# A change to a kernel

A Trainium2 kernel in raw Bass. Each change is traced through the code before it is run; then its result is given, and at the end why.

## The inputs

From the reference program:

~~~python
kernel_name = 'mk_hybrid_d2_jaxref_r8_120c12'
~~~

The reference program's inputs, by name, type and shape:

~~~text
L0_attn_a_x: float32 [16, 256, 128]
L0_attn_a_conv1_w: float32 [512, 1, 5]
L0_attn_a_conv1_b: float32 [512]
L0_attn_a_conv2_w: float32 [128, 4, 5]
L0_attn_a_conv2_b: float32 [128]
L0_attn_a_ln0_g: float32 [128]
L0_attn_a_ln0_b: float32 [128]
L0_attn_a_Wq: float32 [4, 128, 128]
L0_attn_a_bq: float32 [4, 128]
L0_attn_a_Wk: float32 [4, 128, 128]
L0_attn_a_bk: float32 [4, 128]
L0_attn_a_Wv: float32 [4, 128, 128]
L0_attn_a_bv: float32 [4, 128]
L0_attn_a_lnA_g: float32 [4, 128]
L0_attn_a_lnA_b: float32 [4, 128]
L0_attn_a_W1: float32 [128, 512]
L0_attn_a_b1: float32 [512]
L0_attn_a_W2: float32 [512, 128]
L0_attn_a_b2: float32 [128]
L0_attn_a_ln2_g: float32 [128]
L0_attn_a_ln2_b: float32 [128]
L0_attn_b_w_qkv: float32 [384, 128]
L0_attn_b_w_proj: float32 [128, 128]
L0_ffn_router_w: float32 [8, 128]
L0_ffn_router_b: float32 [8]
L0_ffn_expert_w: float32 [8, 128, 128]
L0_ffn_expert_b: float32 [8, 128]
L1_attn_a_Wqkv: float32 [128, 384]
L1_attn_a_bqkv: float32 [384]
L1_attn_a_Wo: float32 [128, 128]
L1_attn_a_bo: float32 [128]
L1_attn_b_Wqkv: float32 [384, 128]
L1_attn_b_bqkv: float32 [384]
L1_attn_b_Wo: float32 [128, 128]
L1_attn_b_bo: float32 [128]
L1_attn_b_wq: float32 [8]
L1_attn_b_wk: float32 [8]
L1_ffn_gamma: float32 [128]
L1_ffn_beta: float32 [128]
L1_ffn_Wr: float32 [128, 8]
L1_ffn_br: float32 [8]
L1_ffn_W1: float32 [8, 128, 512]
L1_ffn_b1: float32 [8, 512]
L1_ffn_W2: float32 [8, 512, 128]
L1_ffn_b2: float32 [8, 128]
~~~

## The kernel

This version passes the check below. Parts that the changes do not touch are left out, as marked.

~~~python
from collections import namedtuple
from contextlib import ExitStack
import numpy as np
import concourse.bass as bass
from concourse import mybir
F32 = mybir.dt.float32
BF16 = mybir.dt.bfloat16
U32 = mybir.dt.uint32
I32 = mybir.dt.int32
ALU = mybir.AluOpType
ACT = mybir.ActivationFunctionType
AX = mybir.AxisListType
P = 128
B = 16
N = 256
NT = N // P
C = 128
NH = 16
HD = C // NH
RW = 32
L = 4
TAPS = 5
PAD = TAPS // 2
MULT = 4
FF = 512
FJ = FF // P
E = 8
# ... lines 28 to 41 stand in the diff
def semaphores(nc, ctx, prefix, names):
    sems = {n: nc.alloc_semaphore(f"{prefix}_{n}") for n in names.split()}
    def clear():
        nc.clear_and_free_semaphores(list(sems.values()))
        nc.all_engine_barrier()
    ctx.callback(clear)
    return sems
def finished(eng, sem, n):
    if isinstance(n, int) and n < 0:
        return
    eng.wait_ge(sem, n + 1)
def held(eng, sem, n, tick):
    if isinstance(n, int) and n < 0:
        return
    finished(eng, sem, n)
    eng.sem_inc(tick, 1)
def turn(nc, out, in_, ident):
    return nc.tensor.matmul(out, lhsT=in_, rhs=ident, start=True, stop=True, is_transpose=True)
# ... lines 60 to 63 left out
def conv_phase(nc, g):
    U = 2
    steps = B // U
    M2 = N // 2
# ... lines 68 to 70 left out
    NG = C // GC
    SH = TAPS + 1
    KR = SH * GC + 1
    QG = P // RW
    SETS = NG // QG
    RING = 3
    with ExitStack() as ctx:
        s = semaphores(nc, ctx, "cv", "x_first x_rest w later zero w1 w2 stats1 mv1 ve1 nm1 rstd1 shift1 out1 rt rT kept im0 im1 im2 "
                                      "c1 gl cy ys yt stats2 mv2 ve2 rstd2 out2 unt h")
        def sb(name, shape, dt=F32):
            return ctx.enter_context(nc.sbuf_tensor("cv_" + name, shape, dt))
# ... lines 82 to 84 left out
        w1 = sb("w1", [P, NG, P])
        v2 = sb("v2", [P, NG * 3 * NT])
        m2 = sb("m2", [P, GC])
        w2 = sb("w2", [P, NG, 3, RW])
        wr = sb("wr", [P, NG, RW])
# ... lines 90 to 99 left out
        ys = sb("ys", [P, SETS, U, M2])
# ... lines 101 to 104 left out
        HT, ident, PS = g["HT"], g["ident"], g["PS"]
# ... lines 106 to 115 left out
        first = 16 * (len(weights) + len(g["first_loads"]))
# ... lines 117 to 121 left out
        def _(sp):
            xd = g["x_dram"].rearrange("b (m p) c -> m b p c", p=NT)
            sp.dma_start(xp[:, 0:2 * U], xd[:, 0:2 * U]).then_inc(s["x_first"], 16)
            for dst, src in g["first_loads"]:
                sp.dma_start(dst, src).then_inc(s["w"], 16)
            for dst, src in weights:
                sp.dma_start(dst, src).then_inc(s["w"], 16)
            for q in range(1, 4):
                sp.dma_start(xp[:, 4 * q:4 * q + 4], xd[:, 4 * q:4 * q + 4]).then_inc(s["x_rest"], 16)
            for i in range(steps):
# ... lines 132 to 136 left out
                if i >= RING:
                    sp.wait_ge(s["cy"], SETS * (i - RING + 1))
# ... lines 139 to 142 left out
                if i == 1:
                    for dst, src in g["loads"]:
                        sp.dma_start(dst, src).then_inc(s["later"], 16)
            sp.wait_ge(s["later"], 16 * len(g["loads"]))
# ... lines 147 to 219 left out
                v.tensor_copy(ys[:, :, :, :].rearrange("p s u m -> p (s u m)"), bank_y).then_inc(s["ys"], 1)
# ... lines 221 to 260 left out
        def _(pe):
            pe.wait_ge(s["w"], first)
# ... lines 263 to 270 left out
            def conv1(i, k):
                if k == 0:
                    pe.wait_ge(s["zero"], 8 + RING)
                    pe.wait_ge(s["w1"], 1)
# ... lines 275 to 280 left out
            def conv2(i, k):
                if k == 0:
                    pe.wait_ge(s["w2"], 1)
                    finished(pe, s["ys"], i - 1)
                pe.wait_ge(s["gl"], SETS * i + k + 1)
# ... lines 286 to 295 left out
            def turn_y(i):
                pe.wait_ge(s["ys"], i + 1)
# ... lines 298 to 325 left out
        def _(act):
            act.preload_act_table_set("gelu_and_others")
            act.wait_ge(s["x_first"], 16)
            def normed1(i):
# ... lines 330 to 333 left out
                for u in range(U):
                    for t in range(NT):
                        k = u * NT + t
                        last = act.activation(r1[:, i % 2, u, t, :], xp[:, i * U + u, t, :], ACT.Identity,
                                              bias=shift[:, k:k + 1], scale=rstd[:, 0, k:k + 1])
                last.then_inc(s["out1"], 1)
            def hidden(i, k):
                act.wait_ge(s["zero"], 8)
                act.wait_ge(s["c1"], SETS * i + k + 1)
# ... lines 343 to 345 left out
            def save(i):
                act.wait_ge(s["unt"], i + 1)
                act.activation(hv[:, i], bank_b.rearrange("c (u p m) -> c u p m", u=U, p=NT), ACT.Identity,
                               bias=g["ln0_b"][:, 0:1], scale=g["ln0_g"][:, 0:1]).then_inc(s["h"], 1)
# ... lines 350 to 358 left out
def linear_phase(nc, g):
    U = 4
    K = B * L
    with ExitStack() as ctx:
        s = semaphores(nc, ctx, "la", "zero pkv pq kv q k qs ks kcs ksum kmean km kvm kvbd kv2 kv2s den dens z qc qsn out yz y "
# ... lines 364 to 370 stand in the diff
        ones = sb("ones", [P, 1])
        h = sb("h", [P, U, N])
        q = sb("q", [P, U, N])
# ... lines 374 to 392 left out
        HT, ident, PS = g["HT"], g["ident"], g["PS"]
        A = [PS[:, 2 * u, :] for u in range(U)]
        D = [PS[:, 2 * u + 1, :] for u in range(U)]
        block = ctx.enter_context(nc.Block())
        def layer(i):
            return i // U % L
        def rows(i, stored):
            return HT[:, i // (U * L) * U + i % U, :] if stored else h[:, i % U, :]
        def source(i):
            return rows(i, layer(i) == 0)
        def target(i):
            return rows(i, layer(i) == L - 1)
        @block.sync
        def _(sp):
            xd = g["x_dram"].rearrange("b (h p) c -> p b h c", p=P)
            sp.dma_start(g["X"][:, :, :, :], xd).then_inc(s["late"], 16)
            for dst, src in g["late_loads"]:
# ... lines 410 to 416 stand in the diff
                some = slice(k * SLOTS, (k + 1) * SLOTS)
                sp.dma_start(g["xs_back"][some, :], g["blank_rows"][some, :]).then_inc(s["rows"], 16)
            sp.wait_ge(s["late"], 16 * (len(g["late_loads"]) + 1))
            sp.wait_ge(s["rows"], 16 * (PARTS + 1) * TILES)
        @block.gpsimd
        def _(pool):
# ... lines 423 to 427 left out
            pool.memset(blank[:, :], 0.0).then_inc(s["blank"], 1)
# ... lines 429 to 449 left out
        def _(v):
# ... lines 451 to 462 left out
            def take_kv(i):
                u = i % U
                bias = g["bkv"][:, layer(i), :].unsqueeze(1).broadcast_to([P, NT, 2 * C])
                v.wait_ge(s["pkv"], i + 1)
                v.tensor_tensor(kv[:, u], A[u].rearrange("p (h c) -> p h c", h=NT), bias, ALU.add).then_inc(s["kv"], 1)
# ... lines 468 to 488 left out
            def scaled(i):
                u = i % U
                v.wait_ge(s["out"], i + 1)
                v.wait_ge(s["z"], i + 1)
                v.tensor_tensor(y[:, u].rearrange("p h (n d) -> p (h n) d", d=HD),
                                A[u][:, 0:N].rearrange("p (n d) -> p n d", d=HD),
                                spread(z[:, u, :], HD), ALU.mult).then_inc(s["yz"], 1)
                v.wait_ge(s["yz"], i + 1)
                yu = y[:, u].rearrange("p h c -> p (h c)")
                v.tensor_tensor(yu, D[u][:, 0:N], yu, ALU.add).then_inc(s["y"], 1)
# ... lines 499 to 645 left out
def ffn_phase(nc, g):
    U = 2
    steps = B // U
    with ExitStack() as ctx:
        s = semaphores(nc, ctx, "ff", "zero fixed tick atick h0 up gl down y yt stats mv vareps rstd un ug ub x")
        def sb(name, shape, dt=F32):
            return ctx.enter_context(nc.sbuf_tensor("ff_" + name, shape, dt))
# ... lines 653 to 662 left out
        X, HT, ident, PS = g["X"], g["HT"], g["ident"], g["PS"]
# ... lines 664 to 760 left out
            def load(i, par):
                held(act, s["y"], (i - 1) * U - 1, s["atick"])
                for u in range(U):
                    act.activation(h[:, par, u, :], hv[:, i, u, :], ACT.Copy).then_inc(s["h0"], 1)
# ... lines 765 to 779 left out
def moe0_phase(nc, g, name):
    U = 2
    steps = B // U
    EB = E // 2
# ... lines 784 to 786 left out
    with ExitStack() as ctx:
        s = semaphores(nc, ctx, name, "zero tick stats mv vareps rstd nm shift r rt rT lg lgb mx d eq rank best hot sum ex w ws wst "
                                      "wsT bias bx acc all side ptick part added")
        def sb(nm, shape, dt=F32):
            return ctx.enter_context(nc.sbuf_tensor(name + nm, shape, dt))
# ... lines 792 to 808 left out
        side = sb("side", [P, 2, EB, U, NT, C])
        X, ident, PS = g["X"], g["ident"], g["PS"]
# ... lines 811 to 814 left out
        first = g["first"][:, :].unsqueeze(1).broadcast_to([P, U * NT, E])
# ... lines 816 to 905 left out
                v.tensor_reduce(wt, dt, AX.X, ALU.add).then_inc(s["sum"], 1)
# ... lines 907 to 1061 left out
def attention_phase(nc, g, name, scale=1.0, norm_eps=None, weights=False, bias=False, causal=False, keep_max=False,
# ... lines 1063 to 1065 left out
    RING = 8
    KEYED = 3 * HD
# ... lines 1068 to 1101 left out
    with ExitStack() as ctx:
        s = semaphores(nc, ctx, name, "zero consts stats mv vareps rstd r rt rT qkv0 qkv1 raw0 raw sq ss sse ln root nwa "
# ... lines 1104 to 1107 left out
        def sb(nm, shape, dt=F32):
            return ctx.enter_context(nc.sbuf_tensor(name + nm, shape, dt))
# ... lines 1110 to 1137 left out
        X, ident, PS = g["X"], g["ident"], g["PS"]
# ... lines 1139 to 1146 left out
        else:
            OB, M0, M1, M2 = PS[:, 4, :], PS[:, 5, :], PS[:, 6, :], PS[:, 7, :]
            bank_qkv, bank_k, bank_q = (M2, M2), M2, M1
        if table:
            rb1 = sb("rb1", [P, E, FJ, E])
            ones8 = sb("ones8", [E, E])
            cs = sb("cs", [E, C])
            vconst = sb("vconst", [E, C])
        block = ctx.enter_context(nc.Block())
# ... lines 1156 to 1158 left out
            return RW * (h % S)
        def steps(step):
            for b in range(B):
                step(b)
# ... lines 1163 to 1173 stand in the diff
                if tail:
                    sp.wait_ge(s["tcm"], HALF)
                sp.wait_ge(route.s["te"], 1)
# ... lines 1177 to 1185 stand in the diff
            pool.memset(eps[:, :], LN_EPS).then_inc(s["zero"], 1)
            if table:
                pool.memset(ones8[:, :], 1.0).then_inc(s["rb0"], 1)
                pool.memset(rb1[:, :, :, :], 0.0).then_inc(s["rb0"], 1)
# ... lines 1190 to 1195 left out
            def prepare_r(b):
# ... lines 1197 to 1202 left out
                if bias:
# ... lines 1204 to 1265 left out
            def sent(b, h):
# ... lines 1267 to 1338 left out
        def _(v):
# ... lines 1340 to 1383 left out
            def prepare_hi(b):
# ... lines 1385 to 1387 left out
                for w in range(2):
                    rows = parts[:, b % 2, :, w, :, 0:KEYED].rearrange("p t n (k d) -> p t n k d", d=HD)
# ... lines 1390 to 1527 left out
                v.tensor_tensor(vconst[:, :], vconst[:, :], OB[0:E, C:2 * C], ALU.add).then_inc(s["vconst"], 1)
# ... lines 1529 to 1955 left out
def routing(nc, ctx, g, name, back=False):
# ... lines 1957 to 1959 left out
    U = PARTS
    def sb(nm, shape, dt=F32):
        return ctx.enter_context(nc.sbuf_tensor(name + nm, shape, dt))
# ... lines 1963 to 1999 left out
    tef = sb("tef", [P, TILES])
    te = sb("te", [P, U, TILES], I32)
    X, ident, xs = g["X"], g["ident"], [g["xs"][0], g["xs_back"] if back else g["xs"][1]]
    xg = X[:, :, :, :].rearrange("p b h c -> p (b h) c")
    first = g["first"][:, :].unsqueeze(1).broadcast_to([P, HALF, E])
    bias = g["rb1"][:, :].unsqueeze(1).broadcast_to([P, GR, E])
# ... lines 2006 to 2060 left out
    def scaled(act, i, side):
        u, _ = part(i)
        act.wait_ge(s["v6"], i + 1)
        act.wait_ge(s["cols"], 2 * i + 2)
        for t in range(2 * side, 2 * side + 2):
            t += i % GROUPS * GR
            last = act.activation(n[:, u, t, 0:C], xg[:, u * HALF + t, :], ACT.Identity, bias=shift2[:, u, t:t + 1],
                                  scale=scale2[:, u, t:t + 1])
        last.then_inc(s["n"], 1)
    def residual(v, i):
        u, _ = part(i)
        v.wait_ge(s["v5"], i + 1)
        v.wait_ge(s["n"], 2 * i + 2)
        for t in range(i % GROUPS * GR, i % GROUPS * GR + GR):
            x = xg[:, u * HALF + t, :]
            last = v.tensor_scalar(x, x, scale1[:, u, t:t + 1], shift1[:, u, t:t + 1], ALU.mult, ALU.add)
        last.then_inc(s["xr"], 1)
    def turn_rows(pe, i, bank):
        pe.wait_ge(s["n"], 2 * i + 2)
        finished(pe, s["nT"], i - 1)
        for t in range(GR):
            last = turn(nc, bank[:, t * P:(t + 1) * P], n[:, i // GROUPS, i % GROUPS * GR + t, 0:C], ident[:, :])
        last.then_inc(s["nt"], 1)
    def take_rows(act, i, bank):
        act.wait_ge(s["nt"], i + 1)
        finished(act, s["lgm"], i - 2)
        act.activation(nT[:, i % 2, :], bank, ACT.Identity, bias=g["beta"][:, 0:1],
                       scale=g["gamma"][:, 0:1]).then_inc(s["nT"], 1)
    def logits(pe, i, bank):
        pe.wait_ge(s["nT"], i + 1)
        finished(pe, s["lgb"], i - 1)
        for t in range(GR):
            last = pe.matmul(bank[:, t * E:(t + 1) * E], lhsT=nT[:, i % 2, t * P:(t + 1) * P], rhs=g["rw1"][:, :],
                             start=True, stop=True)
        last.then_inc(s["lgm"], 1)
    def biased(v, i, bank):
        u, ts = part(i)
        finished(v, s["ex"], u - 1)
        v.wait_ge(s["lgm"], i + 1)
        v.tensor_tensor(lg[:, ts, :], bank[:, 0:GR * E].rearrange("p (t e) -> p t e", e=E), bias, ALU.add)\
         .then_inc(s["lgb"], 1)
    def choose(v, u, part):
# ... lines 2103 to 2110 left out
            v.tensor_reduce(mx[:, :], pr[:, :, :], AX.X, ALU.add).then_inc(s["sum"], 1)
# ... lines 2112 to 2117 left out
        if part == 2:
# ... lines 2119 to 2122 left out
            v.tensor_tensor(h1[:, :, :], h1[:, :, :], first, ALU.mult).then_inc(s["rank1"], 1)
# ... lines 2124 to 2127 left out
        if part == 3:
# ... lines 2129 to 2137 left out
            v.tensor_tensor(h2[:, :, :], h2[:, :, :], first, ALU.mult).then_inc(s["rank2"], 1)
# ... lines 2139 to 2170 left out
    def place(v, u, part, M):
        rank = M[:, 0:HALF * E].rearrange("p (t e) -> p t e", e=E)
        total = M[:, HALF * E:HALF * E + E]
        many = g["many"][:, :].unsqueeze(1).broadcast_to([P, E, MOST])
        number = g["number"][:, :].unsqueeze(2).broadcast_to([P, TILES, E])
        if part == 0:
            v.wait_ge(s["rank"], u + 1)
            v.tensor_tensor(gt[:, :, :], spread(total, MOST), many, ALU.is_gt).then_inc(s["gt"], 1)
            v.wait_ge(s["gt"], u + 1)
            finished(v, s["base"], u - 1)
            v.tensor_reduce(na[:, 8:], gt[:, :, :], AX.X, ALU.add).then_inc(s["many"], 1)
            v.wait_ge(s["many"], u + 1)
# ... lines 2183 to 2189 left out
            v.tensor_scalar(base[:, :], nb[:, 7:7 + E], float(SLOTS), None, ALU.mult).then_inc(s["base"], 1)
# ... lines 2191 to 2195 left out
        if part == 1:
            v.wait_ge(s["ge"], u + 1)
            v.tensor_reduce(tef[:, :], ge[:, :, :], AX.X, ALU.add).then_inc(s["tef"], 1)
# ... lines 2199 to 2201 left out
            v.wait_ge(s["tef"], u + 1)
            v.tensor_scalar(te[:, u, :], tef[:, :], float(E - 1), None, ALU.min).then_inc(s["te"], 1)
# ... lines 2204 to 2210 left out
    def scatter(pool, u, t, k):
        if t == 0 and k == 0:
            pool.wait_ge(s["pos"], u + 1)
            pool.wait_ge(s["n"], 2 * GROUPS * (u + 1))
            if back and u == 1:
                pool.wait_ge(s["ids"], 1)
        pool.indirect_dma_start(xs[u], bass.IndirectOffsetOnAxis(ap=pos[:, u, k, t:t + 1], axis=0),
                                n[:, u, t, 0:C + 2 * (back and u == 1)], None).then_inc(s[f"sc{u}"], 16)
    return Routing(s=s, s1=s1, s2=s2, pos=pos, te=te, tef=tef, clear=clear, consts=consts,
                   stats=stats, aggr=aggr, root=root, residual=residual, scaled=scaled, turn_rows=turn_rows,
                   take_rows=take_rows, logits=logits, biased=biased, choose=choose, exps=exps, count=count, ranks=ranks,
# ... lines 2222 to 2270 stand in the diff
        M, M2 = PS[:, 6, :], PS[:, 7, :]
        block = ctx.enter_context(nc.Block())
# ... lines 2273 to 2312 stand in the diff
            def store_out(u, i):
                og = out.rearrange("(i s) (h p) c -> i p s h c", s=2, p=P)
                sp.wait_ge(s[("cm", "zm")[u]], GR * (i + 1))
                at = u * SETS + i
# ... lines 2317 to 2361 stand in the diff
                                        bass.IndirectOffsetOnAxis(ap=pos[:, 0, k, t:t + 1], axis=0))\
                    .then_inc(s[f"g{t % GY}"], 16)
# ... lines 2364 to 2416 stand in the diff
                v.wait_ge(s[f"g{t % GY}"], 32 * (t // GY + 1))
                v.scalar_tensor_tensor(out=x, in0=gy[:, t % GY, 0, :], scalar=s1[:, 0, t:t + 1], in1=x,
                                       op0=ALU.mult, op1=ALU.add).then_inc(s["cm1"], 1)
                v.wait_ge(s["cm1"], t + 1)
                v.scalar_tensor_tensor(out=x, in0=gy[:, t % GY, 1, :], scalar=s2[:, 0, t:t + 1], in1=x,
                                       op0=ALU.mult, op1=ALU.add).then_inc(s["cm"], 1)
            def combine_back(i):
                v.wait_ge(o["xr"], 2 * GROUPS)
                v.wait_ge(s[f"z{i}"], 32)
                for k, weight in enumerate((s1, s2)):
                    if k:
                        v.wait_ge(s["zm1"], GR * (i + 1))
                    for j in range(GR):
                        t = i * GR + j
                        x = tile_of(1, t)
# ... lines 2432 to 2458 stand in the diff
            relu(0)
# ... lines 2460 to 2498 stand in the diff
                e = expert.pop(q)
# ... lines 2500 to 2517 stand in the diff
            turn_in(1)
            for q in range(Q):
                if q + 1 < Q:
                    up(q + 1)
# ... lines 2522 to 2528 stand in the diff
            def take_in(q):
                act.wait_ge(s["xt"], q + 1)
                finished(act, s["up1"], q - 2)
# ... lines 2532 to 2550 stand in the diff
            for side in range(2):
                route.scaled(act, GROUPS, side)
            take_in(1)
            for q in range(Q):
                if q + 1 < Q:
# ... lines 2556 to 2562 stand in the diff
            return ctx.enter_context(nc.sbuf_tensor(name, shape, dt))
# ... lines 2564 to 2569 stand in the diff
        g["identb"] = sb("identb", [P, P], BF16)
        g["trib"] = sb("trib", [P, P], BF16)
        g["first_loads"], g["loads"], g["late_loads"] = [], [], []
        for n in CONV:
            g[n] = d[n]
        g["wtab"] = nc.dram_tensor("expert_rows", (E, P, WROW), F32, kind="Internal").ap()
        g["wtab_in"] = d["wtab"]
        g["xs"] = [nc.dram_tensor(f"rows_in{u}", (ROWS, C), F32, kind="Internal").ap() for u in range(PARTS)]
        g["xs_back"] = nc.dram_tensor("rows_marked", (ROWS, C + 2), F32, kind="Internal").ap()
        g["blank_rows"] = d["blank_rows"]
        g["z"] = nc.dram_tensor("rows_back", (2 * HALF * P + ROWS, C), F32, kind="Internal").ap()
        g["ys"] = [nc.dram_tensor(f"rows_out{u}", (ROWS, C), F32, kind="Internal").ap() for u in range(PARTS)]
        def const(name, shape, when="loads"):
            g[name] = sb("k_" + name, shape)
            full = g[name][tuple(slice(None) for _ in shape)]
            g[when].append((full, d[name]))
        const("ident", [P, P], "first_loads")
        for n in ("ln0_g", "ln0_b"):
            const(n, [P, 1], "first_loads")
        for n, shape in LATER.items():
            const(n, list(shape), "loads" if n in LINEAR else "late_loads")
# ... lines 2591 to 2596 left out
        g["s1"] = sb("s1", [P, PARTS, HALF])
        g["s2"] = sb("s2", [P, PARTS, HALF])
        g["pos"] = sb("pos", [P, PARTS, 2, HALF], U32)
# ... lines 2600 to 2606 stand in the diff
            sparse_phase(nc, g, "m1a", route)
        with ExitStack() as kept:
            route = routing(nc, kept, g, "m1b", back=True)
            attention_phase(nc, g, "a2", norm_eps=1e-6, weights=True, bias=True, keep_max=True, route=route, tail=True)
# ... lines 2611 to 2613 left out
LATER = {
    "Wq": (P, L, C), "Wkv": (P, L, 2 * C), "bq": (P, L), "bkv": (P, L, 2 * C), "lnA_g": (P, L), "lnA_b": (P, L),
    "head_mask": (P, C), "pair_turn": (P, C), "cosT": (P, NT, C), "sinT": (P, NT, C), "cosF": (P, N), "sinF": (P, N),
    "W1": (P, FF), "b1": (P, FJ), "W2": (P, FJ, C), "b2": (P, 1), "ln2_g": (P, C), "ln2_b": (P, C),
    "rw0": (P, E), "rb0": (P, E), "ew0": (P, E, C), "eb0": (E, C), "first": (P, E),
# ... lines 2619 to 2621 left out
    "gamma": (P, 1), "beta": (P, 1), "rw1": (P, E), "rb1": (P, E), "b1e": (P, E, FJ),
    "W2e": (P, E, FJ, C), "b2e": (E, C),
    "ids": (P, HALF), "trin": (P, P), "many": (P, MOST), "number": (P, TILES),
}
def tables():
# ... lines 2627 to 2641 left out
    t["first"] = np.tile(np.arange(E, 0, -1, dtype=np.float32), (P, 1))
# ... lines 2643 to 2649 left out
    t["many"] = np.tile(np.arange(MOST, dtype=np.float32) * SLOTS, (P, 1))
    t["number"] = np.tile(np.arange(TILES, dtype=np.float32), (P, 1))
    return t
def conv_weights(w1, b1, w2, b2):
    gc, sh = 16, TAPS + 1
    ng = C // gc
    w1 = w1.reshape(ng, gc, MULT, TAPS)
# ... lines 2657 to 2661 left out
    w2 = w2.reshape(ng, gc, MULT, TAPS)
    v2 = np.zeros((NT, MULT, gc, ng, 3, NT), np.float32)
    for par in range(NT):
        for at in range(3):
# ... lines 2666 to 2674 left out
    bias = np.repeat(b1.reshape(ng, 1, gc, MULT).transpose(0, 1, 3, 2), NT, axis=1)
# ... lines 2676 to 2727 left out
~~~

## The check

Each version is built for the chip and then run in the instruction-level simulator with its race detector on. The run must end, and the outputs must be finite and agree with the reference within bounds. A version can fail by a data race, a semaphore race, a deadlock, NaN or inf, wrong values, a read of memory that it has not written, or a refusal by the build. The simulator fills memory that was never written with NaN and refuses most reads of bytes that still belong to an earlier tile.

## Change 1, to the kernel above

~~~diff
--- before.py
+++ after.py
@@ -28,14 +28,15 @@
 GELU_SHIFT = 0.21
 LN_EPS = 1e-5
 LN_EPS_A = 1e-12
-WROW = FF + FJ + C
+WROW = FJ + C
 PARTS = 2
 HALF = B * NT // PARTS
-SLOTS = 2 * P
+SLOTS = P
 MOST = HALF * P // SLOTS
 TILES = 2 * MOST + E - 1
 GY = 6
 ROWS = TILES * SLOTS
+COUPLES = (TILES + 1) // 2
 FETCHED = 3
 GR = 4
 GROUPS = HALF // GR
@@ -364,7 +365,7 @@
                                       "stats mv ve nm rstd shift un unt h blank late rows")
         def sb(name, shape, dt=F32):
             return ctx.enter_context(nc.sbuf_tensor("la_" + name, shape, dt))
-        blank = sb("blank", [P, SLOTS // P * C])
+        blank = sb("blank", [P, C])
         half = sb("half", [P, NT])
         eps = sb("eps", [P, NT])
         minus = sb("minus", [P, NT])
@@ -410,7 +411,7 @@
                 sp.dma_start(dst, src).then_inc(s["late"], 16)
             sp.wait_ge(s["blank"], 1)
             for u in range(PARTS):
-                rows = g["xs"][u].rearrange("(k p f) c -> k p (f c)", p=P, f=SLOTS // P)
+                rows = g["xs"][u].rearrange("(k p) c -> k p c", p=P)
                 for k in range(TILES):
                     sp.dma_start(rows[k], blank[:, :]).then_inc(s["rows"], 16)
             for k in range(TILES):
@@ -1163,11 +1164,12 @@
         if table:
             @block.sync
             def _(sp):
-                sp.dma_start(g["wtab"][:, :, 0:FF + FJ], g["wtab_in"]).then_inc(s["vtab"], 16)
+                sp.dma_start(g["W1e"], g["wtab_in"].rearrange("e p w -> p e w")[:, :, 0:FF]).then_inc(s["vtab"], 16)
+                sp.dma_start(g["wtab"][:, :, 0:FJ], g["wtab_in"][:, :, FF:FF + FJ]).then_inc(s["vtab"], 16)
                 sp.wait_ge(s["vconst"], 1)
-                sp.dma_start(g["wtab"][:, :, FF + FJ:WROW], vconst[:, :].unsqueeze(1).broadcast_to([E, P, C]))\
+                sp.dma_start(g["wtab"][:, :, FJ:WROW], vconst[:, :].unsqueeze(1).broadcast_to([E, P, C]))\
                   .then_inc(s["vtab"], 16)
-                sp.wait_ge(s["vtab"], 32)
+                sp.wait_ge(s["vtab"], 48)
         if route:
             @block.sync
             def _(sp):
@@ -1177,9 +1179,9 @@
                 e = sp.value_load(route.te[0:1, 0, 0:1], min_val=0, max_val=E - 1)
                 sp.dma_start(g["gw"], g["wtab"][bass.ds(e, 1), :, :].rearrange("o p w -> p (o w)")).then_inc(route.s["gw"], 16)
                 sp.wait_ge(route.s["sc0"], 16 * 2 * HALF)
-                rows = g["xs"][0].rearrange("(i h p) c -> p i h c", h=SLOTS // P, p=P)
+                rows = g["xs"][0].rearrange("(i p) c -> p i c", p=P)
                 for i in range(FETCHED):
-                    sp.dma_start(g["gx"][:, i], rows[:, i]).then_inc(route.s[f"gx{i}"], 16)
+                    sp.dma_start(g["gx"][:, i], rows[:, 2 * i:2 * i + 2]).then_inc(route.s[f"gx{i}"], 16)
         @block.gpsimd
         def _(pool):
             pool.memset(half[:, :], -0.5).then_inc(s["zero"], 1)
@@ -2222,49 +2224,54 @@
                    place=place, scatter=scatter)
 def sparse_phase(nc, g, name, route, out=None):
     U = PARTS
-    T2 = SLOTS // P
     Q = U * TILES
+    CQ = U * COUPLES
     RING = 4
     HJ = FJ // 2
     back = out is not None
-    COMBINE = TILES + 4
+    COMBINE = TILES + 8
     FIRST = 3
     SETS = HALF // GR
-    def returned(q):
-        return back and q >= TILES
-    def landed(eng, q):
-        if returned(q):
-            eng.wait_ge(s[f"b{(q - TILES) % RING}"], 32 * ((q - TILES) // RING + 1))
+    def couple(q):
+        return q // TILES * COUPLES + q % TILES // 2
+    def place_in(q):
+        return q % TILES % 2
+    def tiles_in(c):
+        first = c // COUPLES * TILES + c % COUPLES * 2
+        return range(first, min(first + 2, (c // COUPLES + 1) * TILES))
+    def returned(c):
+        return back and c >= COUPLES
+    def landed(eng, c):
+        if returned(c):
+            sent = sum(len(tiles_in(k)) for k in range(COUPLES, c + 1) if k % RING == c % RING)
+            eng.wait_ge(s[f"b{c % RING}"], 16 * sent)
         else:
-            eng.wait_ge(s[f"y{q % RING}"], 16 * (q // RING + 1))
+            eng.wait_ge(s[f"y{c % RING}"], 16 * (c // RING + 1))
     with ExitStack() as ctx:
-        s = semaphores(nc, ctx, name, "w0 w1 w2 w3 x0 x1 x2 x3 xt xT up0 up1 ra rv "
+        s = semaphores(nc, ctx, name, "w00 w01 w10 w11 w20 w21 w30 w31 x0 x1 x2 x3 xt xT up0 up1 ra rv "
                                       "down y y0 y1 y2 y3 g0 g1 g2 g3 g4 g5 cm1 cm stored"
                                       + " b0 b1 b2 b3 side dst z0 z1 z2 z3 zm1 zm" * back)
         o = route.s
         def sb(nm, shape, dt=F32):
             return ctx.enter_context(nc.sbuf_tensor(name + nm, shape, dt))
-        wr = sb("wr", [P, RING, WROW])
-        xin = sb("xin", [P, RING, T2, C + 2 * back])
+        wr = sb("wr", [P, RING, 2, WROW])
+        xin = sb("xin", [P, RING, 2, C + 2 * back])
         xT = sb("xT", [P, 2, SLOTS])
         hid = sb("hid", [P, 2, FJ, SLOTS])
-        yo = sb("yo", [P, RING, T2, C])
+        yo = sb("yo", [P, RING, 2, C])
         if back:
-            side = sb("side", [P, T2])
-            dst = sb("dst", [P, RING, T2], U32)
-            whole = wr[:, :, :].rearrange("p r w -> p (r w)")
-            held_rows = [hid[:, k].rearrange("p j n -> p (j n)") for k in range(2)] + [whole[:, k * GR * T2 * C:(k + 1) * GR * T2 * C]
-                                                                                  for k in range(2)]
-            zy = [t.rearrange("p (k t c) -> p k t c", k=2, t=GR) for t in held_rows]
+            side = sb("side", [P, 1])
+            dst = sb("dst", [P, RING, 2], U32)
+            zy = [g["W1e"][:, 2 * i:2 * i + 2, :].rearrange("p k (t c) -> p k t c", t=GR) for i in range(SETS)]
             zrows = g["z"][0:2 * HALF * P, :].rearrange("(k i t p) c -> k i p t c", k=2, t=GR, p=P)
         gy = g["gy"]
         X, ident, PS = g["X"], g["ident"], g["PS"]
-        W2e = g["W2e"]
+        W1e, W2e = g["W1e"], g["W2e"]
         s1, s2, pos, te = route.s1, route.s2, route.pos, route.te
         xg = X[:, :, :, :].rearrange("p b h c -> p (b h) c")
         xs, ys = [g["xs"][0], g["xs_back"] if back else g["xs"][1]], g["ys"]
-        xt_rows = [rows.rearrange("(i h p) c -> p i h c", h=T2, p=P) for rows in xs]
-        yt_rows = [rows.rearrange("(i h p) c -> p i h c", h=T2, p=P) for rows in ys]
+        xt_rows = [rows.rearrange("(i p) c -> p i c", p=P) for rows in xs]
+        yt_rows = [rows.rearrange("(i p) c -> p i c", p=P) for rows in ys]
         XT = PS[:, 0, :]
         UP = [[PS[:, 1 + 2 * k + j, :] for j in range(2)] for k in range(2)]
         DN = PS[:, 5, :]
@@ -2273,40 +2280,51 @@
         def tile_of(u, t):
             return xg[:, u * HALF + t, :]
         def rows_of(q):
-            return g["gx"][:, q] if q < FETCHED else xin[:, q % RING]
+            c = couple(q)
+            return (g["gx"][:, c] if c < FETCHED else xin[:, c % RING])[:, place_in(q)]
         def weights_of(q):
-            return g["gw"] if q == 0 else wr[:, q % RING, :]
+            return g["gw"] if q == 0 else wr[:, couple(q) % RING, place_in(q)]
         def rows_there(eng, q):
-            if q < FETCHED:
-                eng.wait_ge(o[f"gx{q}"], 16)
+            c = couple(q)
+            if c < FETCHED:
+                eng.wait_ge(o[f"gx{c}"], 16)
             else:
-                eng.wait_ge(s[f"x{q % RING}"], 16 * (q // RING + (q % RING >= FETCHED)))
+                eng.wait_ge(s[f"x{c % RING}"], 16 * (c // RING + (c % RING >= FETCHED)))
         def weights_there(eng, q):
             if q == 0:
                 eng.wait_ge(o["gw"], 16)
             else:
-                eng.wait_ge(s[f"w{q % RING}"], 16 * (q // RING + (q % RING > 0)))
+                c, h = couple(q), place_in(q)
+                loads = sum(h < len(tiles_in(k)) and (k > 0 or h > 0) for k in range(c % RING, c + 1, RING))
+                eng.wait_ge(s[f"w{c % RING}{h}"], 16 * loads)
         @block.sync
         def _(sp):
-            def load_rows(q):
-                u, i = divmod(q, TILES)
-                if q in (FETCHED, TILES):
+            def load_rows(c):
+                u, i = divmod(c, COUPLES)
+                if c in (FETCHED, COUPLES):
                     sp.wait_ge(o[f"sc{u}"], 16 * 2 * HALF)
-                finished(sp, s["xt"], q - RING)
-                if returned(q - RING):
-                    sp.wait_ge(s["dst"], q - RING - TILES + 1)
-                sp.dma_start(xin[:, q % RING, :, 0:xs[u].shape[1]], xt_rows[u][:, i]).then_inc(s[f"x{q % RING}"], 16)
+                if c >= RING:
+                    sp.wait_ge(s["xt"], tiles_in(c - RING)[-1] + 1)
+                if returned(c - RING):
+                    sp.wait_ge(s["dst"], tiles_in(c - RING)[-1] - TILES + 1)
+                many = len(tiles_in(c))
+                sp.dma_start(xin[:, c % RING, 0:many, 0:xs[u].shape[1]], xt_rows[u][:, 2 * i:2 * i + many])\
+                  .then_inc(s[f"x{c % RING}"], 16)
             def load(q):
                 u, i = divmod(q, TILES)
+                c, h = couple(q), place_in(q)
                 if i == (u == 0):
                     sp.wait_ge(o["te"], u + 1)
                 e = sp.value_load(te[0:1, u, i:i + 1], min_val=0, max_val=E - 1)
-                finished(sp, s["y"], q - RING)
-                sp.dma_start(wr[:, q % RING, :], g["wtab"][bass.ds(e, 1), :, :].rearrange("o p w -> p (o w)"))\
-                  .then_inc(s[f"w{q % RING}"], 16)
-            def store(q):
-                sp.wait_ge(s["y"], q + 1)
-                sp.dma_start(yt_rows[q // TILES][:, q % TILES], yo[:, q % RING]).then_inc(s[f"y{q % RING}"], 16)
+                if c >= RING:
+                    sp.wait_ge(s["y"], tiles_in(c - RING)[-1] + 1)
+                sp.dma_start(wr[:, c % RING, h, :], g["wtab"][bass.ds(e, 1), :, :].rearrange("o p w -> p (o w)"))\
+                  .then_inc(s[f"w{c % RING}{h}"], 16)
+            def store(c):
+                u, i = divmod(c, COUPLES)
+                many = len(tiles_in(c))
+                sp.wait_ge(s["y"], tiles_in(c)[-1] + 1)
+                sp.dma_start(yt_rows[u][:, 2 * i:2 * i + many], yo[:, c % RING, 0:many]).then_inc(s[f"y{c % RING}"], 16)
             def load_back(i):
                 for k in range(2):
                     sp.dma_start(zy[i][:, k], zrows[k, i]).then_inc(s[f"z{i}"], 16)
@@ -2317,45 +2335,47 @@
                 sp.dma_start(og[at], X[:, 2 * at:2 * at + 2]).then_inc(s["stored"], 16)
             load(1)
             load(2)
-            for q in range(FETCHED, RING + 2):
-                load_rows(q)
             load(3)
-            for q in range(RING, Q):
-                if q + 2 < Q and not TILES <= q + 2 < TILES + 2:
-                    load_rows(q + 2)
-                if not returned(q - RING):
-                    store(q - RING)
+            load_rows(FETCHED)
+            for q in range(4, 2 * RING):
                 load(q)
-                if q == TILES - 1:
-                    load_rows(TILES)
-                    load_rows(TILES + 1)
-                if back and q in (TILES + 12, TILES + 20):
-                    store_out(0, (q - TILES - 12) // 8)
+            load_rows(RING)
+            load_rows(RING + 1)
+            for c in range(RING, CQ):
+                if c + 2 < CQ and not COUPLES <= c + 2 < COUPLES + 2:
+                    load_rows(c + 2)
+                if not returned(c - RING):
+                    store(c - RING)
+                for q in tiles_in(c):
+                    load(q)
+                if c == COUPLES - 1:
+                    load_rows(COUPLES)
+                    load_rows(COUPLES + 1)
+                if back and c in (COUPLES + 9, COUPLES + 13, COUPLES + 17):
+                    store_out(0, (c - COUPLES - 9) // 4)
             if back:
                 sp.wait_ge(s["down"], Q)
                 sp.wait_ge(s["y"], Q)
                 for k in range(RING):
-                    landed(sp, Q - 1 - k)
+                    landed(sp, CQ - 1 - k)
                 for i in range(SETS):
                     load_back(i)
-                store_out(0, 2)
-                for i in range(SETS - 1):
+                store_out(0, 3)
+                for i in range(SETS):
                     store_out(1, i)
-                store_out(0, 3)
-                store_out(1, 3)
                 sp.wait_ge(s["stored"], B // 2 * 16)
             else:
-                for q in range(Q - RING, Q):
-                    store(q)
+                for c in range(CQ - RING, CQ):
+                    store(c)
                 for k in range(RING):
-                    landed(sp, Q - 1 - k)
+                    landed(sp, CQ - 1 - k)
         @block.gpsimd
         def _(pool):
             def gather(at):
                 t, k = divmod(at, 2)
                 if at == 0:
                     for j in range(RING):
-                        landed(pool, TILES - 1 - j)
+                        landed(pool, COUPLES - 1 - j)
                 if k == 0:
                     finished(pool, s["cm"], t - GY)
                 pool.indirect_dma_start(gy[:, t % GY, k, :], None, ys[0],
@@ -2364,53 +2384,53 @@
             def send_back(q):
                 pool.wait_ge(s["y"], q + 1)
                 pool.wait_ge(s["dst"], q - TILES + 1)
-                for h in range(T2):
-                    pool.indirect_dma_start(g["z"], bass.IndirectOffsetOnAxis(ap=dst[:, q % RING, h:h + 1], axis=0),
-                                            yo[:, q % RING, h, :], None).then_inc(s[f"b{(q - TILES) % RING}"], 16)
+                c, h = couple(q) % RING, place_in(q)
+                pool.indirect_dma_start(g["z"], bass.IndirectOffsetOnAxis(ap=dst[:, c, h:h + 1], axis=0),
+                                        yo[:, c, h, :], None).then_inc(s[f"b{c}"], 16)
             for i in range(GROUPS, 2 * GROUPS):
                 for step in range(3):
                     route.root(pool, i, step)
             for at in range(2 * HALF):
-                pool.wait_ge(s["down"], 8 + at // 3)
+                pool.wait_ge(s["down"], 16 + at // 2)
                 route.scatter(pool, 1, at // 2, at % 2)
             if back:
                 for at in range(FIRST):
                     gather(at)
                 for q in range(TILES, Q):
                     send_back(q)
-                    if q < Q - 2:
+                    if q - TILES + FIRST < 2 * HALF:
                         gather(q - TILES + FIRST)
-                for at in range(Q - 2 - TILES + FIRST, 2 * HALF):
-                    gather(at)
             else:
                 for at in range(2 * HALF):
                     gather(at)
         @block.vector
         def _(v):
             def relu(q):
+                weights_there(v, q)
                 v.wait_ge(s["up1"], q + 1)
                 finished(v, s["down"], q - 2)
                 for j in range(HJ, FJ):
                     last = v.tensor_scalar(hid[:, q % 2, j, :], UP[q % 2][1][:, (j - HJ) * SLOTS:(j - HJ + 1) * SLOTS],
-                                           weights_of(q)[:, FF + j:FF + j + 1], 0.0, ALU.add, ALU.max)
+                                           weights_of(q)[:, j:j + 1], 0.0, ALU.add, ALU.max)
                 last.then_inc(s["rv"], 1)
             def take_out(q):
                 v.wait_ge(s["down"], q + 1)
-                if q >= RING:
-                    landed(v, q - RING)
-                v.tensor_tensor(yo[:, q % RING], DN[:, 0:T2 * C].rearrange("p (h c) -> p h c", h=T2),
-                                weights_of(q)[:, FF + FJ:WROW].unsqueeze(1).broadcast_to([P, T2, C]), ALU.add).then_inc(s["y"], 1)
+                c, h = couple(q), place_in(q)
+                if c >= RING and h == 0:
+                    landed(v, c - RING)
+                v.tensor_tensor(yo[:, c % RING, h, :], DN[:, 0:C], weights_of(q)[:, FJ:WROW], ALU.add).then_inc(s["y"], 1)
             def address(q):
                 at = q - TILES
+                c, h = couple(q), place_in(q)
                 rows_there(v, q)
-                if returned(q - RING):
-                    landed(v, q - RING)
+                if returned(c - RING) and h == 0:
+                    landed(v, c - RING)
                 finished(v, s["dst"], at - 1)
-                v.tensor_scalar(side[:, :], xin[:, q % RING, :, C + 1], route.tef[:, at:at + 1], float(E),
+                v.tensor_scalar(side[:, :], xin[:, c % RING, h, C + 1:C + 2], route.tef[:, at:at + 1], float(E),
                                 ALU.add, ALU.not_equal).then_inc(s["side"], 1)
                 v.wait_ge(s["side"], at + 1)
-                v.scalar_tensor_tensor(out=dst[:, q % RING, :], in0=side[:, :], scalar=float(HALF * P),
-                                       in1=xin[:, q % RING, :, C], op0=ALU.mult, op1=ALU.add).then_inc(s["dst"], 1)
+                v.scalar_tensor_tensor(out=dst[:, c % RING, h:h + 1], in0=side[:, :], scalar=float(HALF * P),
+                                       in1=xin[:, c % RING, h, C:C + 1], op0=ALU.mult, op1=ALU.add).then_inc(s["dst"], 1)
             def combine(t):
                 x = tile_of(0, t)
                 v.wait_ge(o["xr"], GROUPS)
@@ -2432,27 +2452,29 @@
                         v.scalar_tensor_tensor(out=x, in0=zy[i][:, k, j, :], scalar=weight[:, 1, t:t + 1], in1=x,
                                                op0=ALU.mult, op1=ALU.add).then_inc(s[("zm1", "zm")[k]], 1)
             def aside(q):
-                if 1 <= q <= GROUPS:
-                    route.residual(v, q - 1)
-                if 12 <= q < 12 + GROUPS:
-                    route.residual(v, GROUPS + q - 12)
-                if 1 <= q <= GROUPS:
-                    route.biased(v, GROUPS + q - 1, M2)
-                if q == 4:
+                if q < TILES and q % 2:
+                    choice(q // 2)
+                t = (q - TILES - 4) // 2 if back else (q - COMBINE) // 2
+                if q > TILES and t >= 0 and (q - TILES) % 2 == 0 and t < HALF:
+                    combine(t)
+            def choice(k):
+                if 1 <= k <= GROUPS:
+                    route.residual(v, k - 1)
+                if 12 <= k < 12 + GROUPS:
+                    route.residual(v, GROUPS + k - 12)
+                if 1 <= k <= GROUPS:
+                    route.biased(v, GROUPS + k - 1, M2)
+                if k == 4:
                     route.choose(v, 1, 0)
-                if q == 5:
+                if k == 5:
                     route.choose(v, 1, 1)
                     route.choose(v, 1, 2)
-                if q == 6:
+                if k == 6:
                     route.choose(v, 1, 3)
                     route.count(v, 1)
-                if q == 7:
+                if k == 7:
                     route.place(v, 1, 0, M)
                     route.place(v, 1, 1, M)
-                if back and q > TILES and (q - TILES) % 2:
-                    combine((q - TILES) // 2)
-                if not back and COMBINE <= q < COMBINE + HALF:
-                    combine(q - COMBINE)
             for i in range(GROUPS, 2 * GROUPS):
                 route.stats(v, i)
                 route.aggr(v, i)
@@ -2460,39 +2482,33 @@
             for q in range(Q):
                 if q + 1 < Q:
                     relu(q + 1)
-                if returned(q + 1) and q + 1 < Q:
+                if q + 1 < Q and returned(couple(q + 1)):
                     address(q + 1)
                 take_out(q)
                 aside(q)
             if back:
-                combine(HALF - SETS - 1)
                 for i in range(SETS):
-                    combine(HALF - SETS + i)
                     combine_back(i)
-            else:
-                for t in range(Q - COMBINE, HALF):
-                    combine(t)
         @block.tensor
         def _(pe):
             def turn_in(q):
                 rows_there(pe, q)
                 finished(pe, s["xT"], q - 1)
-                for h in range(T2):
-                    last = turn(nc, XT[:, h * P:(h + 1) * P], rows_of(q)[:, h, 0:C], ident[:, :])
-                last.then_inc(s["xt"], 1)
+                turn(nc, XT[:, 0:P], rows_of(q)[:, 0:C], ident[:, :]).then_inc(s["xt"], 1)
             expert = {}
             def up(q):
                 u, i = divmod(q, TILES)
                 if i == 0:
                     pe.wait_ge(o["te"], u + 1)
                 expert[q] = pe.value_load(te[0:1, u, i:i + 1], min_val=0, max_val=E - 1)
+                e = expert[q]
                 pe.wait_ge(s["xT"], q + 1)
-                weights_there(pe, q)
                 for k in range(2):
                     finished(pe, s[("ra", "rv")[k]], q - 2)
                     for j in range(HJ):
                         at = (k * HJ + j) * P
-                        last = pe.matmul(UP[q % 2][k][:, j * SLOTS:(j + 1) * SLOTS], lhsT=weights_of(q)[:, at:at + P],
+                        last = pe.matmul(UP[q % 2][k][:, j * SLOTS:(j + 1) * SLOTS],
+                                         lhsT=W1e[:, bass.ds(e, 1), at:at + P].rearrange("p o c -> p (o c)"),
                                          rhs=xT[:, q % 2, :], start=True, stop=True)
                     last.then_inc(s[("up0", "up1")[k]], 1)
             def down(q):
@@ -2500,18 +2516,17 @@
                 finished(pe, s["y"], q - 1)
                 pe.wait_ge(s["ra"], q + 1)
                 pe.wait_ge(s["rv"], q + 1)
-                for h in range(T2):
-                    for j in range(FJ):
-                        last = pe.matmul(DN[:, h * C:(h + 1) * C], lhsT=hid[:, q % 2, j, h * P:(h + 1) * P],
-                                         rhs=W2e[:, bass.ds(e, 1), j, :].rearrange("p o c -> p (o c)"),
-                                         start=(j == 0), stop=(j == FJ - 1))
+                for j in range(FJ):
+                    last = pe.matmul(DN[:, 0:C], lhsT=hid[:, q % 2, j, :],
+                                     rhs=W2e[:, bass.ds(e, 1), j, :].rearrange("p o c -> p (o c)"),
+                                     start=(j == 0), stop=(j == FJ - 1))
                 last.then_inc(s["down"], 1)
-            def aside(q):
-                if 1 <= q <= GROUPS:
-                    route.logits(pe, GROUPS + q - 1, M2)
-                if q < GROUPS:
-                    route.turn_rows(pe, GROUPS + q, M)
-                if q == 7:
+            def choice(k):
+                if 1 <= k <= GROUPS:
+                    route.logits(pe, GROUPS + k - 1, M2)
+                if k < GROUPS:
+                    route.turn_rows(pe, GROUPS + k, M)
+                if k == 7:
                     route.ranks(pe, 1, M)
             turn_in(0)
             up(0)
@@ -2522,7 +2537,8 @@
                 if q + 2 < Q:
                     turn_in(q + 2)
                 down(q)
-                aside(q)
+                if q < TILES and q % 2:
+                    choice(q // 2)
         @block.scalar
         def _(act):
             act.preload_act_table_set("exp_and_others")
@@ -2532,19 +2548,20 @@
                 act.activation(xT[:, q % 2, :], XT[:, 0:SLOTS], ACT.Identity, bias=g["beta"][:, 0:1],
                                scale=g["gamma"][:, 0:1]).then_inc(s["xT"], 1)
             def relu(q):
+                weights_there(act, q)
                 act.wait_ge(s["up0"], q + 1)
                 finished(act, s["down"], q - 2)
                 for j in range(HJ):
                     last = act.activation(hid[:, q % 2, j, :], UP[q % 2][0][:, j * SLOTS:(j + 1) * SLOTS], ACT.Relu,
-                                          bias=weights_of(q)[:, FF + j:FF + j + 1])
+                                          bias=weights_of(q)[:, j:j + 1])
                 last.then_inc(s["ra"], 1)
-            def aside(q):
-                if q < GROUPS - 1:
+            def choice(k):
+                if k < GROUPS - 1:
                     for side in range(2):
-                        route.scaled(act, GROUPS + 1 + q, side)
-                if q < GROUPS:
-                    route.take_rows(act, GROUPS + q, M)
-                if q == 4:
+                        route.scaled(act, GROUPS + 1 + k, side)
+                if k < GROUPS:
+                    route.take_rows(act, GROUPS + k, M)
+                if k == 4:
                     route.exps(act, 1)
             take_in(0)
             relu(0)
@@ -2556,7 +2573,8 @@
                     relu(q + 1)
                 if q + 2 < Q:
                     take_in(q + 2)
-                aside(q)
+                if q < TILES and q % 2:
+                    choice(q // 2)
 def build(nc, d, out):
     with ExitStack() as ctx:
         def sb(name, shape, dt=F32):
@@ -2564,6 +2582,7 @@
         g = {"x_dram": d["x"]}
         g["X"] = sb("X", [P, B, NT, C])
         g["HT"] = sb("HT", [P, B, N])
+        g["W1e"] = g["HT"][:, :, :].rearrange("p (e x) n -> p e (x n)", e=E)
         g["PS"] = ctx.enter_context(nc.psum_tensor("PS", [P, 8, 512], F32))
         g["parts"] = sb("parts", [P, 2, NT, 2, NH, RW], BF16)
         g["va"] = sb("va", [P, 4, NT, NH, RW])
@@ -2600,7 +2619,7 @@
         g["gy"] = sb("gy", [P, GY, 2, C])
         spare = g["gy"][:, :, :, :].rearrange("p r k c -> p (r k c)")
         g["gw"] = spare[:, 0:WROW]
-        g["gx"] = spare[:, WROW:WROW + FETCHED * SLOTS // P * C].rearrange("p (i h c) -> p i h c", i=FETCHED, c=C)
+        g["gx"] = spare[:, WROW:WROW + FETCHED * 2 * C].rearrange("p (i h c) -> p i h c", i=FETCHED, c=C)
         with ExitStack() as kept:
             route = routing(nc, kept, g, "m1a")
             attention_phase(nc, g, "a1", scale=HD ** -0.5, bias=True, causal=True, keep_max=True, route=route)
~~~

### Trace

1. The hunks, in order.
 - Constants: `WROW` 644 to 132, `SLOTS` 256 to 128, so `MOST` 16, `TILES` 39, `ROWS` 4992; new `COUPLES` 20.
 - Linear phase: `blank` and its DMA views follow one 128-row tile.
 - Attention: first-layer weights go to `g["W1e"]`, the rest to `wtab`; `vtab` waits 48; `gx` takes tile pairs.
 - Sparse phase: couples (c) of tiles (q), rings by couple, semaphores `w00..w31`, `y`/`b` counts by couple, `zy` in `W1e`, dynamic `lhsT`, `choice` on odd q, new combine and store positions.
 - Build: `W1e` is a view of `HT`; `gx` keeps its size, now written `FETCHED * 2 * C`.

2. Constants against routing. 16 blocks of 128 tokens with two choices give 4096 rows; rounding over eight experts needs at most 32 + 7 = 39 tiles, which is `TILES`. One expert can get 2048 rows, 16 tiles, which is `MOST`. `many` holds `MOST` multiples of `SLOTS`. The bound closes. The `gt`/`ge` allocations are left out; the sparse rings shrink (`wr` 2576 to 1056 floats, `hid` 2048 to 1024). `ge` and `gt`, if shaped by these names, grow under 1 KiB.

3. Linear blanking. `rows[k]` is [128, C], as is `blank`. DMAs: 2·39 plus 39 = 117, times 16 = 1872 = `16 * (PARTS + 1) * TILES`. Closed. `blank_rows` host contents are left out.

4. Does `W1e` fit `HT`? `HT` is 16·256 = 4096 floats; `"p (e x) n -> p e (x n)"` gives x = 2, [P, 8, 512]. `wtab_in` has FF + FJ = 516 columns, since it formerly filled `0:FF + FJ`. The source `"e p w -> p e w"[:, :, 0:FF]` has the same shape. The DRAM part writes columns 0:4, `vconst` writes 4:132. Three DMAs, wait 48. The printed attention, routing and sparse phases take `X`, and `HT` only as `W1e`; ffn reads `HT` through `hv`. The call order of the table phase is in left-out lines 2591 to 2596. Printed phases end with `all_engine_barrier` in the `semaphores` callback, so only that order matters, and nothing printed puts a reader of `HT` later.

5. Spare space in `gy`: 6·2·128 = 1536 floats; `gw` 132 + `gx` 768 = 900. `rows[:, 2 * i:2 * i + 2]` is [P, 2, C], equal to `gx[:, i]`. The first gather waits for couples 16 to 19 to be stored, long after `gw`/`gx` are consumed.

6. Index functions. c = 0 holds 0,1; c = 19 holds only 38; c = 20 holds 39,40; c = 39 holds 77. `couple(38)` = 19, `couple(39)` = 20. `COUPLES` is a multiple of `RING`, so slots stay aligned.

7. Row counts. Slot 0 loads c = 4, 8, 12, 16, 20; c = 20 waits 16·5: five loads. Slot 3 loads 3, 7, ..., 23; c = 23 waits 16·(5+1): six. Reuse waits `xt` through the last tile of c-4, and `dst` when that couple is returned, which covers the vector reader. For c = 19, `many` = 1 on both sides.

8. Weight counts. `w00` skips q = 0, as `load(0)` does not exist. `w31` skips k = 19; for c = 23, h = 1 it counts 3, 7, 11, 15, 23 = 5, matching the loads. Could a later increment meet an earlier wait? The next load waits `y` through tile c-4's last; `y` follows `down`, which follows `ra` and `rv`, each after its own `weights_there`. Ordered. PE lost its wait, but no longer reads `wr`; `take_out(q)` follows the vector's `relu(q)`, which waited.

9. Dynamic `lhsT`. `W1e[:, bass.ds(e, 1), at:at + P]` gives 128 partitions by 128 columns, at up to 384. The AP form with `ds` is already used on `wtab`, and a dynamic `W2e` operand on the moving side. The Trainium skill does not restrict the stationary operand's start to a constant; both operands are SBUF reads. Offset e·512 + at is element-aligned. Builder handling of fp32 here is the remaining uncertainty. At most two experts are live before `down` pops one.

10. PSUM: UP banks 1 to 4 use columns 0:256, one bank per engine; DN column 0:128 in bank 5 with `finished(pe, s["y"], q - 1)`; XT bank 0. ACT reads `UP[..][0]`, DVE `UP[..][1]`, different banks. `M` and `M2` keep banks 6 and 7. In PSUM (the Trainium skill, "PSUM — Partial Sum Buffer") collisions are by bank and quadrant; rewriting UP waits on `ra`/`rv` of q-2.

11. Start of SP: `load_rows(4)` waits `xt` 2, `load_rows(5)` waits 4. PE gives `turn_in(3)` at q = 1 after `up(2)`, with rows in `gx1` and weights for relu already issued. No cycle.

12. Middle trip, c = 10: `load_rows(12)` waits `xt` ≥ 18 (`turn_in(17)` at PE q = 15), `store(6)` and `load(20)` wait `y` ≥ 14. Neither needs weights of c = 10. Closed.

13. Crossing parts. At c = 19 SP waits `sc1` 512. Pool scatters wait `down` up to 16 + 31//2 = 31. Correction to any larger reading: at//2 ends at 15, so 31 is right. Weights through tile 38 are already issued, and `choice(7)` at q = 15 makes positions and `te`. So `down` reaches 31 unaided. At c = 23, `load_rows(25)` waits `xt` 43 and `dst` 4; `turn_in(42)` and `address(42)` need only couples up to 21. `take_out(45)` needs store 19, issued in this trip. No cycle.

14. `choice`: odd q from 1 to 37 gives k 0 to 18, including 12 to 15 for residuals. Vector, PE and ACT share the mapping, so the relative order of logits, turns and exps holds.

15. Combines. Not back: q = 47, 49, ..., 77 gives t = 0..15. Back: q = 43..73 gives t = 0..15. Gathers: three first, then q = 39 issues 3, q = 67 issues 31; all 32. Combine t at q = 2t + 43 needs gather 2t + 1, issued for t ≥ 1 after `send_back(2t + 37)`, which is past, and for t = 0 among the first three. The ring wait `cm` ≥ t - 5 is met well ahead. The removed tail calls leave nothing out.

16. Return path. `b3` over couples 23, 27, 31, 35, 39 sends 9 tiles, wait 144. Vector checks `landed` at h = 0 for both halves before rewriting `dst` or `yo`. `side` reuse waits `dst`. `address` uses [P, 1] operands throughout.

17. `zy`: `W1e[:, 2 * i:2 * i + 2, :]` is [P, 2, 4, 128]; four sets fill 4096 floats. The loads come after `down` and `y` reach 78, and matmuls complete in program order (the Trainium skill, "TensorE: Matmul & The Clock Gate"), so no expert read remains. `load_back` also follows `landed` for couples 36 to 39.

18. Output: stores at c = 29, 33, 37 wait `cm` 4, 8, 12, reached at q = 49, 57, 65, whose weights are issued. Then (0,3) and (1,0..3): eight stores, 128 counts. Closed.

19. Weighing. No fault appears in counts, shapes or ordering. The riskiest new access is PE's expert-indexed read of `W1e` over `HT`; it is closed by `sp.wait_ge(s["vtab"], 48)` before the phase barrier and, for its overwrite, by `sp.wait_ge(s["down"], Q)`. The unseen phase order, routing sizes and host table are the residue. A pass is forecast.

Verdict before the run: it passes the check (chance of passing: 81 in 100).

### Result

The version was refused by the build.

~~~text
AssertionError: a register-held lhsT / LDWEIGHTS address is not supported with float32 operands
  line 2626, in build: sparse_phase(nc, g, "m1a", route)
  line 2492, in sparse_phase: @block.tensor
  line 2532, in _: up(0)
  line 2510, in up: last = pe.matmul(UP[q % 2][k][:, j * SLOTS:(j + 1) * SLOTS],
~~~

## Trying a fix

The message names a register-held lhsT with float32 operands, reached from `up(0)`. The change made `lhsT=W1e[:, bass.ds(e, 1), at:at + P]`, whose start depends on the register in `e`; the replaced `weights_of(q)` lay at a fixed ring place. `W1e` and `xT` are F32. Step 9 left exactly this builder question open. `down` has `bass.ds` only on its moving `rhs`, and its `lhsT=hid[...]` is fixed, so no other printed matmul repeats the slip. A repair can put the chosen 512 columns at a fixed address and keep `W1e` resident. `take_in(q)` is the place: it already waits `up1` for q - 2, and its `xT` increment is what `up(q)` awaits, so two buffers filled there by ACT need no new semaphore, only a wait on `te`.

~~~diff
--- before.py
+++ after.py
@@ -2256,4 +2256,5 @@
             return ctx.enter_context(nc.sbuf_tensor(name + nm, shape, dt))
         wr = sb("wr", [P, RING, 2, WROW])
+        wu = sb("wu", [P, 2, FF])
         xin = sb("xin", [P, RING, 2, C + 2 * back])
         xT = sb("xT", [P, 2, SLOTS])
@@ -2502,5 +2503,4 @@
                     pe.wait_ge(o["te"], u + 1)
                 expert[q] = pe.value_load(te[0:1, u, i:i + 1], min_val=0, max_val=E - 1)
-                e = expert[q]
                 pe.wait_ge(s["xT"], q + 1)
                 for k in range(2):
@@ -2509,5 +2509,5 @@
                         at = (k * HJ + j) * P
                         last = pe.matmul(UP[q % 2][k][:, j * SLOTS:(j + 1) * SLOTS],
-                                         lhsT=W1e[:, bass.ds(e, 1), at:at + P].rearrange("p o c -> p (o c)"),
+                                         lhsT=wu[:, q % 2, at:at + P],
                                          rhs=xT[:, q % 2, :], start=True, stop=True)
                     last.then_inc(s[("up0", "up1")[k]], 1)
@@ -2546,4 +2546,9 @@
                 act.wait_ge(s["xt"], q + 1)
                 finished(act, s["up1"], q - 2)
+                u, i = divmod(q, TILES)
+                if i == 0:
+                    act.wait_ge(o["te"], u + 1)
+                e = act.value_load(te[0:1, u, i:i + 1], min_val=0, max_val=E - 1)
+                act.activation(wu[:, q % 2, :], W1e[:, bass.ds(e, 1), :].rearrange("p o c -> p (o c)"), ACT.Copy)
                 act.activation(xT[:, q % 2, :], XT[:, 0:SLOTS], ACT.Identity, bias=g["beta"][:, 0:1],
                                scale=g["gamma"][:, 0:1]).then_inc(s["xT"], 1)
~~~

Every `lhsT` in `up` is now at a fixed address. The copy precedes the `xT` activation on ACT, and reuse waits for `up1` of q - 2. `wu` takes 1024 floats, while `wr` and `hid` gave back 2544. At q = 39 ACT waits `te` 2, produced after `choice(7)` at q = 15, so no cycle appears. The risks are `value_load` and a register-held input on ACT, plus faults of the large change that the build error hid. Chance of passing: 72 in 100.

The patched version passed the check.

The run confirms that the patched version builds and passes, so the hidden faults that the forecast feared did not appear; it was not run on a chip. The patch cures the fault: `W1e` stays resident. It gives up PE's direct read for a copy per tile, which also waits for `xt` without needing it. "lay at a fixed ring place" is inexact for q = 0, which used `g["gw"]`, also fixed.

## Why change 1 failed

The rule comes from the build's message: a float32 stationary operand may not have its address in a register. It concerns the operand's position and dtype, not the bytes behind it. `W1e` inherits its dtype from `sb("HT", [P, B, N])`, whose default is `dt=F32`. Before the change a DMA resolved the expert: its DRAM source held `bass.ds(e, 1)`, while its destination, and so `lhsT`, was fixed when the code was written.

On a chip. The build refuses this version, so no program exists and nothing reaches a chip.

The trace in hindsight. Step 9 went wrong. It reached the exact operand and argued that nothing restricts the stationary operand's start to a constant, then left "Builder handling of fp32 here" as an uncertainty. Its two precedents did not cover the case: `wtab` with `bass.ds` is a DMA source, and `W2e` is the moving side. Legality in the stationary position was assumed.

The printed code showed that the combination was new: among the printed matmuls before the change, the expert-indexed fp32 read was `rhs`, and `lhsT` in `up` came from the static `weights_of(q)`. Step 19 then named this read the riskiest but closed it with `sp.wait_ge(s["vtab"], 48)` and `sp.wait_ge(s["down"], Q)`. Those waits concern when the bytes are written and overwritten, not whether the operand is allowed.

The patched version keeps the counts of steps 7, 8, 12, 13, 15, 16 and 18, and it passed with them.

To carry over. When a change gives `lhsT` of a matmul, or an LDWEIGHTS, an address held in a register, as `bass.ds` does with a loaded value, check the operand's dtype: the builder refuses it with float32. A register index already accepted in `rhs` or in a DMA source is no evidence for `lhsT`.
